# A change to a kernel

A Trainium2 kernel in raw Bass. Each change is traced through the code before it is run; then its result is given, and at the end why.

## The inputs

From the reference program:

~~~python
kernel_name = 'mk_gnn_resnorm_d4_gnn_r32_5c7e2c'
~~~

The reference program's inputs, by name, type and shape:

~~~text
x: float32 [3125, 96]
src: int32 [103125]
dst: int32 [103125]
edge_attr_96: float32 [103125, 96]
edge_weight: float32 [103125]
L0_gnn_weight: float32 [96, 96]
L0_gnn_bias: float32 [96]
L1_gnn_W1: float32 [96, 96]
L1_gnn_b1: float32 [96]
L1_gnn_W2: float32 [96, 96]
L1_gnn_b2: float32 [96]
L1_gnn_W3: float32 [96, 96]
L1_gnn_b3: float32 [96]
L2_gnn_W1: float32 [96, 96]
L2_gnn_b1: float32 [96]
L2_gnn_W2: float32 [96, 96]
L2_gnn_b2: float32 [96]
L2_gnn_gn1_w: float32 [96]
L2_gnn_gn1_b: float32 [96]
L2_gnn_gn1_a: float32 [96]
L2_gnn_gn2_w: float32 [96]
L2_gnn_gn2_b: float32 [96]
L2_gnn_gn2_a: float32 [96]
L3_gnn_Wq: float32 [96, 96]
L3_gnn_bq: float32 [96]
L3_gnn_Wk: float32 [96, 96]
L3_gnn_bk: float32 [96]
L3_gnn_We: float32 [96, 96]
L3_gnn_be: float32 [96]
L3_gnn_Wv: float32 [96, 96]
L3_gnn_bv: float32 [96]
~~~

## The kernel

This version passes the check below. Parts that the changes do not touch are left out, as marked.

~~~python
from contextlib import ExitStack
import numpy as np
import concourse.bass as bass
from concourse import mybir
F32 = mybir.dt.float32
BF16 = mybir.dt.bfloat16
I32 = mybir.dt.int32
ALU = mybir.AluOpType
ACT = mybir.ActivationFunctionType
AX = mybir.AxisListType
P = 128
HALF_P = P // 2
N = 3125
D = 96
E = 103125
HEADS = 8
HD = D // HEADS
NT = -(-N // P)
NPAD = NT * P
LAST = N - (NT - 1) * P
COLS = 3136
BANK = 512
# ... lines 23 to 25 left out
PB = 5
G = 8
NG = -(-E // (P * G))
ET = NG * G
EPAD = ET * P
DUMP = NPAD * COLS
CELLS = DUMP + 2 * P * G
NPAIR = ET // 2
# ... lines 34 to 40 stand in the diff
ROUND = 16
HALF_ROUND = ROUND // 2
Q4 = 4
SPAN_Q = 32
QPARTS = 3
Q_LANES = QPARTS * SPAN_Q
NQ = ET // Q4
SLOTS = 8
ROUNDS = NQ // SLOTS
ROWW = D + HEADS
NACC = 2
Q_ROWS = NPAD + P
ACC_ROWS = NPAD + P
# ... lines 54 to 60 stand in the diff
        stack.callback(self.end)
    def end(self):
        self.nc.clear_and_free_semaphores(self.sems)
        self.nc.all_engine_barrier()
    def sb(self, name, shape, dt=F32):
        return self.stack.enter_context(self.nc.sbuf_tensor(f"{self.name}_{name}", shape, dt))
    def ps(self, name, shape):
        return self.stack.enter_context(self.nc.psum_tensor(f"{self.name}_{name}", shape, F32))
    def sem(self, name):
        self.sems.append(self.nc.alloc_semaphore(f"{self.name}_{name}"))
        return self.sems[-1]
# ... lines 72 to 85 left out
def per_feature(row):
    return row.unsqueeze(1).broadcast_to((P, NT, D))
def reaches(step, n):
# ... lines 89 to 95 stand in the diff
        zero = mem.sb("zero", [P, COLS])
        w = mem.sb("w", [P, ET])
        rest = mem.sb("rest", [P, ET])
# ... lines 99 to 101 left out
        fdst_i = mem.sb("fdst_i", [P, ET], I32)
        fsrc = mem.sb("fsrc", [P, ET])
        fdst = mem.sb("fdst", [P, ET])
# ... lines 105 to 107 left out
        before = mem.sb("before", [P, P], BF16)
# ... lines 109 to 117 left out
        loaded = mem.sem("loaded")
        zero_ready = mem.sem("zero_ready")
# ... lines 120 to 122 left out
        consts_ready = mem.sem("consts_ready")
# ... lines 124 to 130 left out
        block = ctx.enter_context(nc.Block())
# ... lines 132 to 151 left out
        def _(act):
            act.wait_ge(zero_ready, 1)
            zeros = zero[:, :].unsqueeze(1).broadcast_to((P, 2, COLS))
            rows = adj[0:DUMP, :].rearrange("(t p c) two -> t p (c two)", p=P, c=COLS)
            with act.Fori(0, NT) as t:
                act.dma_start(rows[bass.ds(t, 1)].squeeze(0).rearrange("p (a c) -> p a c", a=2),
                              zeros).then_inc(zeroed, 16)
            act.dma_start(adj[DUMP:CELLS, :].rearrange("(p a) two -> p (a two)", p=P),
                          zero[:, 0:4 * G]).then_inc(zeroed, 16)
# ... lines 161 to 212 left out
        @block.vector
        def _(dve):
# ... lines 215 to 220 stand in the diff
            dve.drain()
            nc.vector.scalar_tensor_tensor(fkey[:], fsrc[:], float(COLS), fdst[:], ALU.mult, ALU.add).then_inc(flat_keys, 1)
            dve.wait_ge(consts_ready, 2)
# ... lines 224 to 294 left out
def first_pass(nc, x_nm, adj, adj_count, adj_weight, x, agg):
    ctx = ExitStack()
    with ctx:
        mem = Phase(nc, ctx, "first_pass")
# ... lines 299 to 306 left out
        loaded = mem.sem("loaded")
# ... lines 308 to 315 left out
        block = ctx.enter_context(nc.Block())
# ... lines 317 to 377 left out
        def _(dve):
# ... lines 379 to 401 left out
            with dve.Fori(1, NT // 2) as i:
                for s in range(2):
                    scale(2 * i + s, s, i)
# ... lines 405 to 416 stand in the diff
        lo2 = mem.sb("lo2", [P, ET, 2], BF16)
        place2 = mem.sb("place2", [P, ET, 2], BF16)
# ... lines 419 to 426 stand in the diff
        place_of = mem.sb("place_of", [P, PLACES], BF16)
# ... lines 428 to 443 stand in the diff
        hot_ready = mem.sem("hot_ready")
        parts_ready = mem.sem("parts_ready")
# ... lines 446 to 449 left out
        weights_stored = [mem.sem(f"weights_stored{q}") for q in range(SLOTS_B)]
# ... lines 451 to 455 left out
        osd_ready = mem.sem("osd_ready")
        block = ctx.enter_context(nc.Block())
# ... lines 458 to 483 stand in the diff
                sp.dma_start(w_blocks[b].rearrange("p (t c) -> p t c", c=LANES), strip[:, 1, :, slot(b)]).then_inc(weights_stored[b % SLOTS_B], 16)
                sp.wait_ge(converted, b + 1)
                sp.dma_start(c_blocks[b], counts[:].rearrange("p t c -> p (t c)")).then_inc(counts_stored, 16)
            for q in range(SLOTS_B):
                sp.wait_ge(weights_stored[q], 16 * -(-(NT - 1 - q) // SLOTS_B))
# ... lines 489 to 492 left out
            sp.dma_start(w_blocks[b].rearrange("p (t c) -> p t c", c=LANES), strip[:, 1, :, slot(b)]).then_inc(last_stored, 16)
            sp.wait_ge(converted, b + 1)
            sp.dma_start(c_blocks[b], counts[:].rearrange("p t c -> p (t c)")).then_inc(last_stored, 16)
# ... lines 496 to 501 stand in the diff
                    pool.wait_ge(folded, b // SLOTS_B + 1)
                    nc.gpsimd.memset(strip[:, :, :, RING:RING + REACH], 0.0).then_inc(cleared, 1)
                pool.wait_ge(converted, b + 1)
                nc.gpsimd.memset(strip[:, 0, :, slot(b)], 0.0).then_inc(cleared, 1)
                pool.wait_ge(weights_stored[b % SLOTS_B], 16 * (b // SLOTS_B + 1))
# ... lines 507 to 527 stand in the diff
                    for j in range(G):
                        for part in range(2 if j < BY_ACT else 1):
                            done = nc.scalar.activation(hot_lo[s][:, 1 + part, j, :], hot_lo[s][:, 0, j, :], ACT.Copy,
                                                        scale=parts[:, part, bass.ds(g * G + j, 1)])
                        if j % 2 == 1:
# ... lines 533 to 544 stand in the diff
            def spots(g):
                why = "the first node of the place of a tile in the reach of its four, cut off at its end"
# ... lines 547 to 553 stand in the diff
                    for u in range(2):
# ... lines 555 to 561 left out
                        for m in range(Q4):
# ... lines 563 to 571 left out
                            for part in range(3):
# ... lines 573 to 628 stand in the diff
            def same(table, g, n):
                return table[:, bass.ds(g * G, G), :].unsqueeze(2).broadcast_to((P, G, n, 2))
# ... lines 631 to 636 left out
            def places(g, s, half):
                n, m = PLACES // 2, G // 2
                table = place2[:, bass.ds(g * G + half * m, m), :].unsqueeze(2).broadcast_to((P, m, n, 2))
                row = place_of[:].rearrange("p (a two) -> p a two", two=2).unsqueeze(1).broadcast_to((P, m, n, 2))
                nc.vector.tensor_tensor(pairs(hot[s][:, half * m:(half + 1) * m, :], n), row, table, ALU.is_equal).then_inc(hot_ready, 1)
# ... lines 642 to 657 left out
            def add(q, u, at):
                cells = strip[:, :, :, bass.ds(at, REACH)]
                if reaches(q, 1):
                    dve.wait_ge(added, q)
# ... lines 662 to 674 stand in the diff
                for k in batches:
                    g, s = 4 * r - 2 + k, (k + 1) % 2
# ... lines 677 to 688 stand in the diff
                        places(g + 1, s, 0)
                    if closes and not folds:
# ... lines 691 to 697 left out
                    if more:
# ... lines 699 to 721 stand in the diff
    PASSES = 6
# ... lines 723 to 729 left out
        mem = Phase(nc, ctx, "graph_layers")
# ... lines 731 to 743 left out
        rest = [mem.sb(f"rest{s}", [P, PB, D]) for s in range(2)]
# ... lines 745 to 769 left out
        turn = [mem.ps(f"turn{s}", [P, BANK]) for s in range(2)]
        prod = [mem.ps(f"prod{s}", [P, BANK]) for s in range(2)]
        deg = [mem.ps(f"deg{s}", [P, BANK]) for s in range(2)]
        loaded = mem.sem("loaded")
        crow_loaded = mem.sem("crow_loaded")
        wrow_loaded = mem.sem("wrow_loaded")
        consts_ready = mem.sem("consts_ready")
        w_landed = [mem.sem(f"w_landed{s}") for s in range(W_SLOTS)]
        c_landed = [mem.sem(f"c_landed{s}") for s in range(C_SLOTS)]
        rest_ready = mem.sem("rest_ready")
        piece_ready = mem.sem("piece_ready")
# ... lines 781 to 827 left out
        block = ctx.enter_context(nc.Block())
# ... lines 829 to 1343 left out
        mem = Phase(nc, ctx, "first_layer_out")
# ... lines 1345 to 1347 left out
        bias = mem.sb("bias0", [P, D])
        degs = mem.sb("degs", [P, NT, 2])
        loop = mem.sb("loop", [P, NT, P])
# ... lines 1351 to 1358 left out
        loaded = mem.sem("loaded")
# ... lines 1360 to 1373 left out
        block = ctx.enter_context(nc.Block())
# ... lines 1375 to 1388 left out
        def _(act):
            act.wait_ge(xT_ps, 1)
            nc.scalar.copy(xT[:], acc[0:D, 0:NPAD]).then_inc(xT_ready, 1)
            act.wait_ge(cj_max, 1)
            nc.scalar.activation(cj[:], cj[:], ACT.Sqrt).then_inc(cj_sqrt, 1)
            act.wait_ge(var_ready, 1)
            nc.scalar.activation(sd[:], stats[2][:], ACT.Sqrt, bias=eps[:, 0:1]).then_inc(sd_ready, 1)
# ... lines 1396 to 1449 left out
def convolutions(nc, adj_count, adj_weight, weights, rows, columns, ident, x, w_deg, eps):
# ... lines 1451 to 1454 left out
    with ctx:
        mem = Phase(nc, ctx, "convolutions")
        table = mem.sb("table", [P, SLOTS, COLS])
# ... lines 1458 to 1465 left out
        zero = mem.sb("zero2", [P, BANK], BF16)
# ... lines 1467 to 1475 left out
        loaded = mem.sem("loaded")
# ... lines 1477 to 1496 left out
        block = ctx.enter_context(nc.Block())
# ... lines 1498 to 1593 left out
        def _(dve):
# ... lines 1595 to 1609 left out
            for k in range(PASSES):
# ... lines 1611 to 1623 left out
                    def finish(b):
                        if k < W_PASSES - 1:
                            nc.vector.scalar_tensor_tensor(tiles(g, b), tiles(tmp, b), 0.0,
                                                           dis[:, PB * b:PB * (b + 1)].unsqueeze(2).broadcast_to((P, PB, D)),
                                                           ALU.max, ALU.mult).then_inc(g_ready, 1)
                        else:
                            nc.vector.tensor_tensor(tiles(tmp, b), tiles(tmp, b), tiles(x, b), ALU.add)
# ... lines 1631 to 1672 left out
                for h, (lo, hi) in enumerate(((0, HALF), (HALF, N))):
                    dve.wait_ge(relu_ready, 2 * n + h + 1)
                    nc.vector.tensor_tensor(agg[:, lo:hi], agg[:, lo:hi], xT[:, lo:hi], ALU.add).then_inc(hT_ready, 1)
# ... lines 1676 to 1682 left out
                else:
                    dve.wait_ge(turned_ps, 3)
                    nc.vector.tensor_copy(by_bank(tmp), node_major(acc)).then_inc(turned_read, 1)
                    dve.drain()
                    nc.vector.tensor_tensor(tmp[:], tmp[:], x[:], ALU.add)
# ... lines 1688 to 1751 stand in the diff
            nc.vector.tensor_scalar(lane[:], lane[:], 1.0 / QPARTS, -1.0 / QPARTS, ALU.mult, ALU.add)
            dve.drain()
            nc.vector.tensor_scalar(lane[:], lane[:], 12582912.0, None, ALU.add)
            dve.drain()
# ... lines 1756 to 1799 stand in the diff
        mem = Phase(nc, ctx, "attention_tables")
# ... lines 1801 to 1803 left out
        zero = mem.sb("tzero", [P, D])
        acc = mem.ps("acc3", [P, 4 * BANK])
        loaded = mem.sem("loaded")
# ... lines 1807 to 1812 left out
        block = ctx.enter_context(nc.Block())
        H = 4 * BANK // P
        @block.sync
        def _(sp):
            sp.dma_start(wkvq[0:D, :], kvq_w).then_inc(loaded, 16)
            sp.dma_start(wkvq[D:D + 1, :], kvq_b).then_inc(loaded, 16)
            sp.wait_ge(ones_ready, 1)
            sp.dma_start(q_dram[NPAD:Q_ROWS, :], zero[:]).then_inc(tables_stored, 16)
            sp.wait_ge(kvq_read[0], NT // 2 + 1)
            sp.wait_ge(kvq_read[1], NT // 2)
            sp.dma_start(kv_dram.rearrange("(t p) c -> p t c", p=P), kvq[:, :, 0:2 * D]).then_inc(tables_stored, 16)
            sp.dma_start(q_dram[0:NPAD, :].rearrange("(t p) c -> p t c", p=P), kvq[:, :, 2 * D:3 * D]).then_inc(tables_stored, 16)
            sp.wait_ge(tables_stored, 48)
        @block.scalar
        def _(act):
            act.wait_ge(xT_ps, 1)
            nc.scalar.copy(xT[0:D, 0:H * P], acc[0:D, 0:H * P]).then_inc(xT_ready, 1)
            act.wait_ge(xT_ps, 2)
            nc.scalar.copy(xT[0:D, H * P:NPAD], acc[0:D, 0:NPAD - H * P]).then_inc(xT_ready, 1)
            for t in range(0, NT, 2):
                act.wait_ge(kvq_ps, t + 1)
                at = (t % 4) * BANK
                nc.scalar.copy(kvq[:, t, :], acc[:, at:at + 3 * D]).then_inc(kvq_read[0], 1)
# ... lines 1836 to 1853 left out
        def _(dve):
            nc.vector.memset(zero[:], 0.0)
            nc.vector.memset(xT[D:D + 1, :], 1.0).then_inc(ones_ready, 1)
            for t in range(1, NT, 2):
                dve.wait_ge(kvq_ps, t + 1)
                at = (t % 4) * BANK
                nc.vector.tensor_copy(kvq[:, t, :], acc[:, at:at + 3 * D]).then_inc(kvq_read[1], 1)
# ... lines 1861 to 1863 left out
        mem = Phase(nc, ctx, "attention_windowed")
        iota_i = mem.sb("viota_i", [P, SPAN_Q], I32)
        iota = mem.sb("viota", [P, SPAN_Q])
# ... lines 1867 to 1890 left out
        loaded = mem.sem("loaded")
        iota_ready = mem.sem("iota_ready")
# ... lines 1893 to 1895 left out
        src_ready = mem.sem("src_ready")
# ... lines 1897 to 1908 left out
        tile_ready = mem.sem("tile_ready")
# ... lines 1910 to 1914 left out
        block = ctx.enter_context(nc.Block())
# ... lines 1916 to 2159 left out
        mem = Phase(nc, ctx, "attention_general")
# ... lines 2161 to 2164 left out
        before = mem.sb("abefore", [P, P])
        zero = mem.sb("azero", [P, 26 * ROWW])
# ... lines 2167 to 2185 left out
        loaded = mem.sem("loaded")
        consts_ready = mem.sem("consts_ready")
        zero_ready = mem.sem("zero_ready")
# ... lines 2189 to 2202 left out
        block = ctx.enter_context(nc.Block())
# ... lines 2204 to 2380 left out
        mem = Phase(nc, ctx, "attention_out")
# ... lines 2382 to 2391 left out
        block = ctx.enter_context(nc.Block())
        @block.sync
        def _(sp):
            sp.wait_ge(out_ready, 1)
            sp.dma_start(out[0:(NT - 1) * P, :].rearrange("(t p) d -> p t d", p=P), result[:, 0:NT - 1, :]).then_inc(out_stored, 16)
            sp.dma_start(out[(NT - 1) * P:N, :], result[0:LAST, NT - 1, :]).then_inc(out_stored, 16)
            sp.wait_ge(out_stored, 32)
        @block.scalar
        def _(act):
            act.wait_ge(var_ready, 1)
            nc.scalar.activation(sd[:], stats[2][:], ACT.Sqrt, bias=eps[:, 0:1]).then_inc(sd_ready, 1)
# ... lines 2403 to 2415 left out
def build(nc, a):
    def dram(name, shape):
        return nc.dram_tensor(name, shape, F32).ap()
    adj = dram("adj", [CELLS, 2])
    adj_count = dram("adj_count", [NPAD, COLS])
    adj_weight = dram("adj_weight", [NPAD, COLS])
    key_dram = dram("key_dram", [EPAD])
    dstf_dram = dram("dstf_dram", [EPAD])
    kv_dram = dram("kv_dram", [NPAD, 2 * D])
    q_dram = dram("q_dram", [Q_ROWS, D])
    sums_dram = [dram(f"sums_dram{i}", [ACC_ROWS, ROWW]) for i in range(NACC)]
    q3_dram = nc.dram_tensor("q3_dram", [N + P, QPARTS * D], BF16).ap()
    w_blocks = dram("w_blocks", [NT, P, NT * LANES])
    c_blocks = nc.dram_tensor("c_blocks", [NT, P, NT * P], BF16).ap()
    columns = [a[f"L2_gnn_{k}"] for k in ("b1", "gn1_w", "gn1_b", "gn1_a", "b2", "gn2_w", "gn2_b", "gn2_a")]
    with (
        nc.sbuf_tensor("ident", [P, P], F32) as ident,
        nc.sbuf_tensor("eps", [P, 2], F32) as eps,
        nc.sbuf_tensor("src_i", [P, ET], I32) as src_i,
        nc.sbuf_tensor("dst_i", [P, ET], I32) as dst_i,
        nc.sbuf_tensor("rel", [P, ET], F32) as rel,
        nc.sbuf_tensor("minus_node", [P, NQ], F32) as minus_node,
        nc.sbuf_tensor("first_node", [1, NQ], I32) as first_node,
        nc.sbuf_tensor("in_reach", [1, ET], I32) as in_reach,
        nc.sbuf_tensor("is_sorted", [1, 1], I32) as is_sorted,
# ... lines 2441 to 2466 stand in the diff
                convolutions(nc, adj_count, adj_weight,
                             [a[k] for k in ("L1_gnn_W1", "L1_gnn_W2", "L1_gnn_W3", "L2_gnn_W1", "L2_gnn_W2")],
                             [a[k] for k in ("L1_gnn_b1", "L1_gnn_b2", "L1_gnn_b3")], columns, ident, x, w_deg, eps)
                attention_tables(nc, a["kvq_w"], a["kvq_b"], kv_dram, q_dram, ident, x)
                with nc.sbuf_tensor("total_all", [P, NT, ROWW], F32) as total:
# ... lines 2472 to 2501 left out
    for name, value in given.items():
# ... lines 2503 to 2506 left out
    for name, value in arrays.items():
# ... lines 2508 to 2512 left out
~~~

## The check

Each version is built for the chip and then run in the instruction-level simulator with its race detector on. The run must end, and the outputs must be finite and agree with the reference within bounds. A version can fail by a data race, a semaphore race, a deadlock, NaN or inf, wrong values, a read of memory that it has not written, or a refusal by the build. The simulator fills memory that was never written with NaN and refuses most reads of bytes that still belong to an earlier tile.

## Change 1, to the kernel above

~~~diff
--- before.py
+++ after.py
@@ -34,7 +34,6 @@
 WINDOW = 8
 REACH = 20
 PLACES = NT * WINDOW
-CENTRE = PLACES // 2
 LANES = N // NT
 SLOTS_B = 4
 RING = SLOTS_B * LANES
@@ -54,7 +53,7 @@
 LN_EPS = 1e-5
 GN_EPS = 1e-5
 assert NG % 2 == 1 and NT % 5 == 0 and NQ - SLOTS * ROUNDS == 2 and CELLS < 1 << 24
-assert CENTRE <= 256 and NT * REACH <= BANK and LANES * NT == N and LANES + 2 < P and (NPAIR + HALF_ROUND - 1) // ROUND == NT and (NT - 1) % SLOTS_B == 0
+assert PLACES <= 256 and NT * REACH <= BANK and LANES * NT == N and LANES + 2 < P and (NPAIR + HALF_ROUND - 1) // ROUND == NT and (NT - 1) % SLOTS_B == 0
 class Phase:
     def __init__(self, nc, stack, name):
         self.nc, self.stack, self.name, self.sems = nc, stack, name, []
@@ -89,7 +88,7 @@
     return not isinstance(step, int) or step >= n
 def later(i, s, n):
     return i + (s + n) // SLOTS, (s + n) % SLOTS
-def build_adjacency(nc, key, w_cols, src_flat, dst_flat, key_dram, dstf_dram, adj):
+def build_adjacency(nc, key, dst_i, w_cols, src_flat, dst_flat, key_dram, dstf_dram, adj):
     ctx = ExitStack()
     with ctx:
         mem = Phase(nc, ctx, "build_adjacency")
@@ -215,6 +214,10 @@
             nc.vector.memset(zero[:], 0.0).then_inc(zero_ready, 1)
             nc.vector.memset(one[:], 1.0)
             nc.vector.memset(wv[:, :, 0:2], 1.0)
+            nc.vector.tensor_copy(rest[:], dst_i[:])
+            dve.drain()
+            nc.vector.scalar_tensor_tensor(key[:], key[:], float(COLS), rest[:], ALU.mult, ALU.add)
+            dve.drain()
             dve.wait_ge(loaded, 48)
             nc.vector.tensor_copy(fsrc[:], fsrc_i[:])
             nc.vector.tensor_copy(fdst[:], fdst_i[:])
@@ -405,12 +408,11 @@
             scale(NT - 1, 0, NT // 2)
             dve.wait_ge(tiles_done, NT)
             nc.vector.tensor_copy(agg[0:D + 2, HALF:N], acc[0:D + 2, HALF:N])
-def add_edges(nc, src_i, key, dst_f, first_node, in_reach, w_cols, x_lanes, ident, ci, x, w_blocks, c_blocks, last_stored):
+def add_edges(nc, key, dst_f, ring_col, in_reach, parts, hi_f, strip, x_lanes, ident, ci, x, w_blocks, c_blocks, last_stored):
     ctx = ExitStack()
     with ctx:
         mem = Phase(nc, ctx, "add_edges")
         counts = mem.sb("counts", [P, NT, P], BF16)
-        strip = mem.sb("strip", [P, 2, NT, RING + REACH])
         hot_lo = [mem.sb(f"hot_lo{s}", [P, 4, G, P], BF16) for s in range(2)]
         hot = [mem.sb(f"hot{s}", [P, G, PLACES], BF16) for s in range(2)]
         hot_hi = [mem.sb(f"hot_hi{s}", [P, G, NT + 1], BF16) for s in range(2)]
@@ -419,8 +421,6 @@
         third2 = mem.sb("third2", [P, ET, 2], BF16)
         middle2 = mem.sb("middle2", [P, ET, 2], BF16)
         hi = mem.sb("hi", [P, ET], BF16)
-        hi_f = mem.sb("hi_f", [P, ET])
-        parts = mem.sb("parts", [P, 2, ET])
         piece = mem.sb("piece", [P, ET], BF16)
         iota_i = mem.sb("iota_i", [P, PLACES], I32)
         lane_of = mem.sb("lane_of", [P, LANES + 1], BF16)
@@ -428,16 +428,17 @@
         tile_of = mem.sb("tile_of", [P, NT + 1], BF16)
         nought = mem.sb("nought", [1, P], BF16)
         noughts = mem.sb("noughts", [1, NT * REACH], BF16)
-        zero = mem.sb("zero", [P, 1])
-        start = mem.sb("start", [1, NQ])
-        turn = mem.sb("turn", [1, NQ])
-        ring_col = mem.sb("ring_col", [1, NQ], I32)
         ps_four = [mem.ps(f"ps_four{s}", [P, 2, BANK]) for s in range(2)]
         ps_odeg = mem.ps("ps_odeg", [P, NT + 1])
-        loaded = mem.sem("loaded")
         x_loaded = mem.sem("x_loaded")
         iota_ready = mem.sem("iota_ready")
-        zero_ready = mem.sem("zero_ready")
+        rows_ready = mem.sem("rows_ready")
+        tile_ready = mem.sem("tile_ready")
+        hi_f_ready = mem.sem("hi_f_ready")
+        hi_ready = mem.sem("hi_ready")
+        rest_ready = mem.sem("rest_ready")
+        piece_ready = mem.sem("piece_ready")
+        middle_ready = mem.sem("middle_ready")
         noughts_ready = mem.sem("noughts_ready")
         strip_clear = mem.sem("strip_clear")
         lo_ready = mem.sem("lo_ready")
@@ -458,26 +459,20 @@
         LAST_ROUND = NT
         BY_ACT = G // 2
         CONVERT_AT = (5, 7, 8, 10, 11)
-        def rounds(eng, body, written_out=False):
-            body(0, 0, range(2, 4))
-            if written_out:
-                for r in range(1, LAST_ROUND):
-                    body(r, r % SLOTS_B, range(4))
-                body(LAST_ROUND, LAST_ROUND % SLOTS_B, range(NG - (4 * LAST_ROUND - 2)))
-                return
-            for r in range(1, 5):
-                body(r, r % SLOTS_B, range(4))
-            with eng.Fori(1, (LAST_ROUND - 1) // SLOTS_B) as i:
-                for q in range(SLOTS_B):
-                    body(SLOTS_B * i + (q + 1), (q + 1) % SLOTS_B, range(4))
-            body(LAST_ROUND, LAST_ROUND % SLOTS_B, range(NG - (4 * LAST_ROUND - 2)))
+        def rounds(eng, body, apart):
+            body(0, range(2, 4))
+            for r in range(1, apart):
+                body(r, range(4))
+            if apart < LAST_ROUND:
+                with eng.Fori(apart, LAST_ROUND) as r:
+                    body(r, range(4))
+            body(LAST_ROUND, range(NG - (4 * LAST_ROUND - 2)))
         def slot(q):
             return slice((q % SLOTS_B) * LANES, (q % SLOTS_B + 1) * LANES)
         def is_last(g):
             return isinstance(g, int) and g == NG - 1
         @block.sync
         def _(sp):
-            sp.dma_start(parts[:, 0, :], w_cols).then_inc(loaded, 16)
             sp.dma_start(x[0:LANES], x_lanes).then_inc(x_loaded, 16)
             for b in range(NT - 1):
                 sp.wait_ge(block_done, b + 1)
@@ -496,6 +491,9 @@
         @block.gpsimd
         def _(pool):
             nc.gpsimd.iota(iota_i[:], pattern=[[1, PLACES]], base=0, channel_multiplier=0).then_inc(iota_ready, 1)
+            nc.gpsimd.memset(nought[:], 0.0).then_inc(noughts_ready, 1)
+            nc.gpsimd.memset(noughts[:], 0.0).then_inc(noughts_ready, 1)
+            pool.wait_ge(hi_f_ready, 1)
             nc.gpsimd.memset(strip[:, :, :, slot(2).start:RING + REACH], 0.0).then_inc(strip_clear, 1)
             for b in range(NT - 2):
                 if b % SLOTS_B == 0:
@@ -507,21 +505,28 @@
                 nc.gpsimd.memset(strip[:, 1, :, slot(b)], 0.0).then_inc(cleared, 1)
         @block.scalar
         def _(act):
-            act.wait_ge(zero_ready, 1)
-            for q in range(2):
-                for table in range(2):
-                    nc.scalar.activation(strip[:, table, :, slot(q)], zero[:].unsqueeze(2).broadcast_to((P, NT, LANES)),
-                                         ACT.Copy).then_inc(strip_clear, 1)
-            def convert(r, rm, n):
+            act.wait_ge(iota_ready, 1)
+            nc.scalar.activation(lane_of[:], iota_i[:, 0:LANES + 1], ACT.Copy).then_inc(rows_ready, 1)
+            act.wait_ge(rest_ready, 1)
+            nc.scalar.activation(piece[:], parts[:, 2, :], ACT.Copy).then_inc(piece_ready, 1)
+            nc.scalar.activation(tile_of[:], iota_i[:, 0:NT + 1], ACT.Copy).then_inc(rows_ready, 1)
+            nc.scalar.activation(place_of[:], iota_i[:], ACT.Copy).then_inc(rows_ready, 1)
+            act.wait_ge(hi_f_ready, 1)
+            nc.scalar.activation(hi[:], hi_f[:], ACT.Copy).then_inc(hi_ready, 1)
+            act.wait_ge(piece_ready, 1)
+            nc.scalar.activation(parts[:, 1, :], piece[:], ACT.Copy).then_inc(middle_ready, 1)
+            nc.scalar.activation(middle2[:], piece[:].unsqueeze(2).broadcast_to((P, ET, 2)), ACT.Copy).then_inc(middle_ready, 1)
+            act.wait_ge(middle_ready, 1)
+            def convert(r, n):
                 if n == 0:
                     act.wait_ge(block_done, r - 1)
                     if reaches(r, 3):
                         act.wait_ge(counts_stored, 16 * (r - 2))
                 some = slice(n * NT // 5, (n + 1) * NT // 5)
-                done = nc.scalar.activation(counts[:, some, 0:LANES], strip[:, 0, some, slot(rm + 2)], ACT.Copy)
+                done = nc.scalar.activation(counts[:, some, 0:LANES], strip[:, 0, some, bass.ds((r + 2) % SLOTS_B * LANES, LANES)], ACT.Copy)
                 if n == 4:
                     done.then_inc(converted, 1)
-            def body(r, rm, batches):
+            def body(r, batches):
                 for k in batches:
                     g, s = 4 * r - 2 + k, k % 2
                     act.wait_ge(lo_ready, g + 1)
@@ -533,12 +538,12 @@
                             done.then_inc(parts_ready, 1)
                             u = 4 * k + j // 2
                             if u in CONVERT_AT and reaches(r, 2):
-                                convert(r, rm, CONVERT_AT.index(u))
-            rounds(act, body)
+                                convert(r, CONVERT_AT.index(u))
+            rounds(act, body, 3)
             act.wait_ge(odeg_ready, 1)
             nc.scalar.activation(ci[:], ci[:], ACT.Sqrt).then_inc(osd_ready, 1)
             for n in range(5):
-                convert(LAST_ROUND + 1, (LAST_ROUND + 1) % SLOTS_B, n)
+                convert(LAST_ROUND + 1, n)
         @block.tensor
         def _(pe):
             pe.wait_ge(noughts_ready, 2)
@@ -547,7 +552,7 @@
                 _, at = nc.values_load_multi_w_load_instructions(in_reach[0:1, bass.ds(G * g, G)], engines=(mybir.EngineType.PE,), min_val=0,
                                                                  max_val=REACH - WINDOW, skip_runtime_bounds_check_because=why)
                 return at
-            def body(r, rm, batches):
+            def body(r, batches):
                 for k in batches:
                     g, s = 4 * r - 2 + k, k % 2
                     at = spots(g)
@@ -573,56 +578,20 @@
                                 last = nc.tensor.matmul(cells[:, 1], hot_lo[s][:, 1 + part, e, :], hot[s][:, e, :],
                                                         start=False, stop=m == Q4 - 1 and part == 2)
                         last.then_inc(multiplied, 1)
-            rounds(pe, body)
+            rounds(pe, body, 1)
         @block.vector
         def _(dve):
-            nc.vector.memset(zero[:], 0.0).then_inc(zero_ready, 1)
-            nc.vector.memset(nought[:], 0.0).then_inc(noughts_ready, 1)
-            nc.vector.memset(noughts[:], 0.0).then_inc(noughts_ready, 1)
-            nc.vector.tensor_copy(key[:], src_i[:])
-            nc.vector.tensor_copy(start[:], first_node[:])
-            nc.vector.memset(turn[:], 0.0)
+            nc.vector.tensor_scalar(hi_f[:], hi_f[:], 12582912.0, None, ALU.subtract).then_inc(hi_f_ready, 1)
+            nc.vector.tensor_tensor(parts[:, 2, :], parts[:, 2, :], parts[:, 3, :].bitcast(BF16)[:, 0:ET], ALU.subtract).then_inc(rest_ready, 1)
             for s in range(2):
                 nc.vector.memset(hot_lo[s][:, 0, :, LANES + 1:P], 0.0)
-            nc.vector.memset(counts[:], 0.0)
-            dve.wait_ge(iota_ready, 1)
-            nc.vector.tensor_copy(lane_of[:], iota_i[:, 0:LANES + 1])
-            nc.vector.tensor_copy(tile_of[:], iota_i[:, 0:NT + 1])
-            nc.vector.tensor_scalar(place_of[:], iota_i[:], -float(CENTRE), None, ALU.add)
-            dve.drain()
-            nc.vector.tensor_scalar(hi_f[:], key[:], 1.0 / LANES, -0.496, ALU.mult, ALU.add)
+            nc.vector.memset(counts[:, :, LANES:P], 0.0)
+            dve.drain()
             for s in range(2):
                 nc.vector.memset(hot_lo[s][:, 0, :, LANES + 1:LANES + 2], 1.0)
-            for j in range(1, -(-(N + 8) // RING)):
-                dve.drain()
-                nc.vector.scalar_tensor_tensor(turn[:], start[:], float(j * RING), turn[:], ALU.is_ge, ALU.add)
-                if j == 1:
-                    nc.vector.tensor_scalar(hi_f[:], hi_f[:], 12582912.0, None, ALU.add)
-                if j == 2:
-                    nc.vector.tensor_scalar(hi_f[:], hi_f[:], 12582912.0, None, ALU.subtract)
-            dve.drain()
-            nc.vector.scalar_tensor_tensor(start[:], turn[:], -float(RING), start[:], ALU.mult, ALU.add)
+            dve.wait_ge(hi_f_ready, 1)
             nc.vector.scalar_tensor_tensor(lo2[:], hi_f[:].unsqueeze(2).broadcast_to((P, ET, 2)), -float(LANES),
                                            key[:].unsqueeze(2).broadcast_to((P, ET, 2)), ALU.mult, ALU.add)
-            nc.vector.tensor_copy(hi[:], hi_f[:])
-            dve.drain()
-            nc.vector.tensor_copy(ring_col[:], start[:])
-            nc.vector.scalar_tensor_tensor(dst_f[:], hi_f[:], float(WINDOW), dst_f[:], ALU.mult, ALU.add)
-            dve.wait_ge(loaded, 16)
-            nc.vector.tensor_copy(piece[:], parts[:, 0, :])
-            dve.drain()
-            nc.vector.tensor_scalar(place2[:], dst_f[:].unsqueeze(2).broadcast_to((P, ET, 2)), -float(CENTRE), None, ALU.add)
-            nc.vector.tensor_tensor(parts[:, 1, :], parts[:, 0, :], piece[:], ALU.subtract)
-            dve.drain()
-            nc.vector.tensor_copy(parts[:, 0, :], piece[:])
-            dve.drain()
-            nc.vector.tensor_copy(piece[:], parts[:, 1, :])
-            dve.drain()
-            nc.vector.tensor_copy(middle2[:], piece[:].unsqueeze(2).broadcast_to((P, ET, 2)))
-            nc.vector.tensor_tensor(third2[:], parts[:, 1, :].unsqueeze(2).broadcast_to((P, ET, 2)),
-                                    piece[:].unsqueeze(2).broadcast_to((P, ET, 2)), ALU.subtract)
-            dve.drain()
-            nc.vector.tensor_copy(parts[:, 1, :], piece[:])
             dve.drain()
             def pairs(a, n):
                 return a.rearrange("p g (a two) -> p g a two", two=2)
@@ -662,13 +631,15 @@
                 dve.wait_ge(multiplied, q + 1)
                 nc.vector.tensor_tensor(cells, cells, ps_four[u][:, :, 0:NT * REACH].rearrange("p c (t n) -> p c t n", n=REACH),
                                         ALU.add).then_inc(added, 1)
-            def finish(r, rm):
-                loop = strip[0:LANES, 1, bass.ds(r - 2, 1), slot(rm + 2)].squeeze(1)
+            def finish(r):
+                loop = strip[0:LANES, 1, bass.ds(r - 2, 1), slot(r + 2)].squeeze(1)
                 nc.vector.tensor_tensor(loop, loop, ident[0:LANES, 0:LANES], ALU.add).then_inc(block_done, 1)
             def fold(r):
                 nc.vector.tensor_tensor(strip[:, :, :, 0:REACH], strip[:, :, :, 0:REACH], strip[:, :, :, RING:RING + REACH],
                                         ALU.add).then_inc(folded, 1)
-            def body(r, rm, batches):
+            def body(r, batches):
+                if r == 1:
+                    dve.wait_ge(strip_clear, 1)
                 if reaches(r, 3):
                     dve.wait_ge(cleared, 2 * (r - 2) + (r - 3) // SLOTS_B + 1)
                 ats = columns(4 * r - 2 + batches[0], 2 * len(batches))
@@ -677,12 +648,12 @@
                     more = not is_last(g)
                     at = ats[2 * (k - batches[0]):]
                     closes = k == 0 and reaches(r, 2)
-                    folds = closes and rm == 2
+                    folds = closes and r % SLOTS_B == 2
                     if more:
                         lanes(g + 1, s)
                     if closes and not folds:
                         dve.wait_ge(added, 2 * g)
-                        finish(r, rm)
+                        finish(r)
                     if more:
                         tiles(g + 1, s)
                         third(g + 1, s)
@@ -699,23 +670,31 @@
                         places(g + 1, s, 1)
                     if folds:
                         dve.wait_ge(folded, (r - 2) // SLOTS_B + 1)
-                        finish(r, rm)
+                        finish(r)
                         dve.wait_ge(block_done, r - 1)
                     add(2 * g + 1, 1, at[1])
+            dve.wait_ge(rows_ready, 3)
             lanes(0, 0)
+            nc.vector.scalar_tensor_tensor(place2[:], hi_f[:].unsqueeze(2).broadcast_to((P, ET, 2)), float(WINDOW),
+                                           dst_f[:].unsqueeze(2).broadcast_to((P, ET, 2)), ALU.mult, ALU.add)
+            dve.wait_ge(hi_ready, 1)
             tiles(0, 0)
+            dve.wait_ge(piece_ready, 1)
+            nc.vector.tensor_tensor(third2[:], parts[:, 2, :].unsqueeze(2).broadcast_to((P, ET, 2)),
+                                    piece[:].unsqueeze(2).broadcast_to((P, ET, 2)), ALU.subtract)
+            dve.drain()
             third(0, 0)
+            places(0, 0, 0)
+            dve.wait_ge(middle_ready, 2)
             middle(0, 0)
-            places(0, 0, 0)
             places(0, 0, 1)
-            dve.wait_ge(strip_clear, 5)
-            rounds(dve, body, written_out=True)
+            rounds(dve, body, LAST_ROUND)
             dve.wait_ge(odeg_ps, 1)
             nc.vector.tensor_scalar(ci[:], ps_odeg[:, 0:NT], 1.0, None, ALU.max).then_inc(odeg_ready, 1)
             dve.wait_ge(added, NQ)
             fold(LAST_ROUND + 1)
             dve.wait_ge(folded, (LAST_ROUND - 1) // SLOTS_B + 1)
-            finish(LAST_ROUND + 1, (LAST_ROUND + 1) % SLOTS_B)
+            finish(LAST_ROUND + 1)
             dve.wait_ge(osd_ready, 1)
             nc.vector.reciprocal(ci[:], ci[:])
 def graph_layers(nc, w_blocks, c_blocks, weights, rows, columns, kvq_w, kvq_b, kv_dram, q3_dram, ident, ci, x, eps, last_stored):
@@ -1688,64 +1667,121 @@
                     dve.drain()
                     layer_norm(nc, dve, stats, tmp, x, mean, sd, var_ready, sd_ready, 2)
                     dve.drain()
-def examine_edges(nc, src_i, dst_i, dst_cols, src_cols, dst_flat, dstf_dram, key, dst_f, rel, minus_node, first_node, in_reach, is_sorted, ident, eps):
+def examine_edges(nc, src_i, dst_i, dst_cols, src_cols, dst_flat, w_cols, dstf_dram, key, dst_f, rel, minus_node, first_node,
+                  in_reach, is_sorted, parts, hi_f, ring_col, strip, ident, eps):
     ctx = ExitStack()
     with ctx:
         mem = Phase(nc, ctx, "examine_edges")
-        srcf = mem.sb("srcf", [P, ET])
         fdst_i = mem.sb("fdst_i", [P, ET], I32)
         fdst = mem.sb("fdst", [P, ET])
         lane_i = mem.sb("lane_i", [P, 1], I32)
         lane = mem.sb("lane", [P, 1])
+        zero = mem.sb("zero", [P, 1])
         block_i = mem.sb("block_i", [P, NT + 2, 2 * ROUND], I32)
         block_f = mem.sb("block_f", [P, NT + 2, 2 * ROUND])
         ones = mem.sb("wones", [P, P])
-        first = mem.sb("first", [P, ET])
-        slack = mem.sb("slack", [P, 7, ET])
-        least = mem.sb("least", [P, 7])
-        outside = mem.sb("outside", [P, 7])
+        steps = mem.sb("steps", [P, NQ])
+        reach = mem.sb("reach", [P, ET])
+        in_block = mem.sb("in_block", [P, ET])
+        repeat = mem.sb("repeat", [P, ET - 2])
+        off_block = mem.sb("off_block", [P, ET])
+        middle = mem.sb("middle", [P, 1])
+        least = mem.sb("least", [P, 1])
+        turn = mem.sb("turn", [1, NQ])
+        start = mem.sb("start", [1, NQ])
+        most = mem.sb("most", [P, 3])
+        limit = mem.sb("limit", [P, 3])
+        outside = mem.sb("outside", [P, 4])
+        verdict = mem.sb("verdict", [1, 1])
         ps_first = mem.ps("ps_first", [P, 2 * BANK])
-        ps_out = mem.ps("ps_out", [1, 7])
-        loaded = mem.sem("loaded")
+        ps_out = mem.ps("ps_out", [1, 4])
+        dst_loaded = mem.sem("dst_loaded")
+        src_loaded = mem.sem("src_loaded")
+        flat_loaded = mem.sem("flat_loaded")
+        w_loaded = mem.sem("w_loaded")
         lane_ready = mem.sem("lane_ready")
-        consts_ready = mem.sem("consts_ready")
+        zero_ready = mem.sem("zero_ready")
+        block_ready = mem.sem("block_ready")
+        block_f_ready = mem.sem("block_f_ready")
+        ident_ready = mem.sem("ident_ready")
         dst_ready = mem.sem("dst_ready")
-        flat_loaded = mem.sem("flat_loaded")
+        src_ready = mem.sem("src_ready")
+        middle_ready = mem.sem("middle_ready")
+        in_block_ready = mem.sem("in_block_ready")
+        off_block_ready = mem.sem("off_block_ready")
         flat_ready = mem.sem("flat_ready")
         flat_stored = mem.sem("flat_stored")
         first_ps = mem.sem("first_ps")
+        steps_ready = mem.sem("steps_ready")
+        reach_ready = mem.sem("reach_ready")
+        high_ready = mem.sem("high_ready")
         outside_ready = mem.sem("outside_ready")
         out_ps = mem.sem("out_ps")
         block = ctx.enter_context(nc.Block())
         @block.sync
         def _(sp):
-            sp.dma_start(dst_i[:], dst_cols).then_inc(loaded, 16)
-            sp.dma_start(src_i[:], src_cols).then_inc(loaded, 16)
+            sp.dma_start(dst_i[:], dst_cols).then_inc(dst_loaded, 16)
+            sp.dma_start(src_i[:], src_cols).then_inc(src_loaded, 16)
             sp.dma_start(fdst_i[:], dst_flat).then_inc(flat_loaded, 16)
+            sp.dma_start(parts[:, 2, :], w_cols).then_inc(w_loaded, 16)
             sp.wait_ge(flat_ready, 1)
             sp.dma_start(dstf_dram.rearrange("(p a) -> p a", p=P), fdst[:]).then_inc(flat_stored, 16)
             sp.wait_ge(flat_stored, 16)
         @block.gpsimd
         def _(pool):
+            nc.gpsimd.memset(zero[:], 0.0).then_inc(zero_ready, 1)
+            nc.gpsimd.memset(middle[:], 0.5 - LANES).then_inc(middle_ready, 1)
             nc.gpsimd.iota(lane_i[:], pattern=[[1, 1]], base=0, channel_multiplier=1).then_inc(lane_ready, 1)
-            nc.gpsimd.iota(block_i[:], pattern=[[LANES, NT + 2], [0, 2 * ROUND]], base=-LANES, channel_multiplier=0)
+            nc.gpsimd.iota(block_i[:], pattern=[[LANES, NT + 2], [0, 2 * ROUND]], base=-LANES, channel_multiplier=0).then_inc(block_ready, 1)
             nc.gpsimd.memset(ident[:], 0.0)
             pool.drain()
             nc.gpsimd.affine_select(out=ident[:], in_=ident[:], compare_op=ALU.not_equal, fill=1.0, base=0,
-                                    pattern=[[-1, P]], channel_multiplier=1).then_inc(consts_ready, 1)
+                                    pattern=[[-1, P]], channel_multiplier=1).then_inc(ident_ready, 1)
+        @block.scalar
+        def _(act):
+            def clear(table, q):
+                nc.scalar.activation(strip[:, table, :, q * LANES:(q + 1) * LANES],
+                                     zero[:].unsqueeze(2).broadcast_to((P, NT, LANES)), ACT.Copy)
+            act.wait_ge(block_ready, 1)
+            nc.scalar.activation(block_f[:], block_i[:], ACT.Copy).then_inc(block_f_ready, 1)
+            act.wait_ge(dst_loaded, 16)
+            nc.scalar.activation(first_node[:], dst_i[0:1, :].rearrange("p (q k) -> p q k", k=Q4)[:, :, 0], ACT.Copy)
+            act.wait_ge(src_loaded, 16)
+            nc.scalar.activation(key[:], src_i[:], ACT.Copy).then_inc(src_ready, 1)
+            act.wait_ge(middle_ready, 1)
+            act.wait_ge(in_block_ready, 1)
+            nc.scalar.activation(off_block[:], in_block[:], ACT.Abs, bias=middle[:]).then_inc(off_block_ready, 1)
+            act.wait_ge(flat_loaded, 16)
+            nc.scalar.activation(fdst[:], fdst_i[:], ACT.Copy).then_inc(flat_ready, 1)
+            act.wait_ge(w_loaded, 16)
+            nc.scalar.activation(parts[:, 3, :].bitcast(BF16)[:, 0:ET], parts[:, 2, :], ACT.Copy).then_inc(high_ready, 1)
+            act.wait_ge(zero_ready, 1)
+            clear(0, 0)
+            act.wait_ge(steps_ready, 1)
+            nc.scalar.activation(minus_node[:], steps[:], ACT.Identity, scale=-1.0, bias=lane[:])
+            clear(1, 0)
+            act.wait_ge(reach_ready, 1)
+            nc.scalar.activation(in_reach[:], reach[0:1], ACT.Copy)
+            clear(0, 1)
+            clear(1, 1)
+            act.wait_ge(high_ready, 1)
+            nc.scalar.activation(parts[:, 0, :], parts[:, 3, :].bitcast(BF16)[:, 0:ET], ACT.Copy)
         @block.tensor
         def _(pe):
             pe.wait_ge(dst_ready, 1)
             nc.tensor.matmul(ps_first[:, 0:BANK], ones[0:1, :], dst_f[0:1, 0:BANK], start=True, stop=True)
             nc.tensor.matmul(ps_first[:, BANK:ET], ones[0:1, :], dst_f[0:1, BANK:ET], start=True, stop=True).then_inc(first_ps, 1)
-            pe.wait_ge(outside_ready, 1)
+            pe.wait_ge(outside_ready, 2)
             nc.tensor.matmul(ps_out[:], ones[:, 0:1], outside[:], start=True, stop=True).then_inc(out_ps, 1)
         @block.vector
         def _(dve):
+            def by_four(row):
+                return row.rearrange("p (q k) -> p q k", k=Q4)
             nc.vector.memset(ones[:], 1.0)
             nc.vector.memset(eps[:, 0:1], LN_EPS)
             nc.vector.memset(eps[:, 1:2], GN_EPS)
-            nc.vector.memset(slack[:], 0.0)
+            for n, value in enumerate((LANES - 0.5, -1.0, WINDOW - 1.0)):
+                nc.vector.memset(limit[:, n:n + 1], value)
             dve.wait_ge(lane_ready, 1)
             nc.vector.tensor_copy(lane[:], lane_i[:])
             dve.drain()
@@ -1756,44 +1792,42 @@
             nc.vector.tensor_scalar(lane[:], lane[:], 12582912.0, None, ALU.subtract)
             dve.drain()
             nc.vector.tensor_scalar(lane[:], lane[:], -1.0, None, ALU.mult)
-            dve.wait_ge(loaded, 32)
-            nc.vector.tensor_copy(srcf[:], src_i[:])
+            dve.wait_ge(dst_loaded, 16)
             nc.vector.tensor_copy(dst_f[:], dst_i[:]).then_inc(dst_ready, 1)
-            dve.wait_ge(flat_loaded, 16)
-            nc.vector.tensor_copy(fdst[:], fdst_i[:]).then_inc(flat_ready, 1)
-            dve.wait_ge(consts_ready, 1)
-            nc.vector.tensor_copy(block_f[:], block_i[:])
+            dve.wait_ge(dst_ready, 1)
+            nc.vector.tensor_tensor(repeat[:], dst_f[:, 0:ET - 2], dst_f[:, 2:ET], ALU.subtract)
+            nc.vector.tensor_scalar(turn[:], by_four(dst_f[0:1])[:, :, 0], 1.0 / RING, -0.499, ALU.mult, ALU.add)
+            dve.wait_ge(block_f_ready, 1)
+            nc.vector.tensor_tensor(in_block[:], dst_f[:], block_f[:].rearrange("p w k -> p (w k)")[:, ROUND:ROUND + ET], ALU.subtract).then_inc(in_block_ready, 1)
+            nc.vector.tensor_scalar(turn[:], turn[:], 12582912.0, None, ALU.add)
+            nc.vector.tensor_reduce(most[:, 1:2], repeat[:], AX.X, ALU.max)
+            nc.vector.tensor_scalar(turn[:], turn[:], 12582912.0, None, ALU.subtract)
+            dve.drain()
+            nc.vector.scalar_tensor_tensor(ring_col[:], turn[:], -float(RING), by_four(dst_f[0:1])[:, :, 0], ALU.mult, ALU.add)
+            dve.wait_ge(off_block_ready, 1)
+            nc.vector.tensor_reduce(most[:, 0:1], off_block[:], AX.X, ALU.max)
             dve.wait_ge(first_ps, 1)
-            nc.vector.tensor_copy(first[:], ps_first[:, 0:ET])
-            dve.drain()
-            nc.vector.scalar_tensor_tensor(key[:], srcf[:], float(COLS), dst_f[:], ALU.mult, ALU.add)
-            steps = first[:].rearrange("p (q k) -> p q k", k=Q4)[:, :, 0]
-            nc.vector.tensor_copy(first_node[:], steps[0:1])
-            nc.vector.tensor_scalar(minus_node[:], steps, -1.0, lane[:], ALU.mult, ALU.add)
-            nc.vector.tensor_tensor(rel[:].rearrange("p (q k) -> p q k", k=Q4), dst_f[:].rearrange("p (q k) -> p q k", k=Q4),
-                                    steps.unsqueeze(2).broadcast_to((P, NQ, Q4)), ALU.subtract)
-            nc.vector.tensor_tensor(slack[:, 0, :], dst_f[:], first[:], ALU.subtract)
-            nc.vector.tensor_tensor(slack[:, 1, 0:ET - 1], first[:, 1:ET], dst_f[:, 0:ET - 1], ALU.subtract)
-            nc.vector.tensor_tensor(slack[:, 3, :].rearrange("p (q k) -> p q k", k=Q4), first[:].rearrange("p (q k) -> p q k", k=Q4),
-                                    steps.unsqueeze(2).broadcast_to((P, NQ, Q4)), ALU.subtract)
-            nc.vector.tensor_tensor(slack[:, 4, :], dst_f[:], block_f[:].rearrange("p w k -> p (w k)")[:, ROUND:ROUND + ET], ALU.subtract)
-            nc.vector.scalar_tensor_tensor(slack[:, 6, 2:ET], dst_f[:, 2:ET], -1.0, dst_f[:, 0:ET - 2], ALU.add, ALU.subtract)
-            dve.drain()
-            nc.vector.tensor_scalar(in_reach[:], slack[0:1, 3, :], float(REACH - WINDOW), None, ALU.min)
-            nc.vector.tensor_scalar(slack[:, 2, :], slack[:, 3, :], -float(REACH - WINDOW), 0.0, ALU.add, ALU.max)
-            nc.vector.tensor_scalar(slack[:, 5, :], slack[:, 4, :], -1.0, 2.0 * LANES - 1.0, ALU.mult, ALU.add)
-            dve.drain()
-            nc.vector.tensor_tensor(dst_f[:], slack[:, 0, :], slack[:, 2, :], ALU.add)
-            dve.drain()
-            nc.vector.tensor_scalar(slack[:, 2, :], dst_f[:], -1.0, WINDOW - 1.0, ALU.mult, ALU.add)
-            dve.drain()
-            nc.vector.tensor_reduce(least[:], slack[:], AX.X, ALU.min)
-            dve.drain()
-            nc.vector.tensor_scalar(outside[:], least[:], 0.0, None, ALU.is_lt).then_inc(outside_ready, 1)
+            nc.vector.tensor_copy(steps[:], by_four(ps_first[:, 0:ET])[:, :, 0]).then_inc(steps_ready, 1)
+            dve.wait_ge(steps_ready, 1)
+            nc.vector.tensor_tensor(by_four(reach[:]), by_four(ps_first[:, 0:ET]), steps[:].unsqueeze(2).broadcast_to((P, NQ, Q4)), ALU.subtract)
+            nc.vector.tensor_tensor(by_four(rel[:]), by_four(dst_f[:]), steps[:].unsqueeze(2).broadcast_to((P, NQ, Q4)), ALU.subtract)
+            dve.drain()
+            nc.vector.tensor_scalar(reach[:], reach[:], 0.0, float(REACH - WINDOW), ALU.max, ALU.min).then_inc(reach_ready, 1)
+            dve.wait_ge(reach_ready, 1)
+            nc.vector.tensor_tensor(dst_f[:], rel[:], reach[:], ALU.subtract)
+            dve.drain()
+            nc.vector.tensor_reduce(most[:, 2:3], dst_f[:], AX.X, ALU.max)
+            nc.vector.tensor_reduce(least[:], dst_f[:], AX.X, ALU.min)
+            dve.drain()
+            nc.vector.tensor_tensor(outside[:, 0:3], most[:], limit[:], ALU.is_gt).then_inc(outside_ready, 1)
+            nc.vector.tensor_scalar(outside[:, 3:4], least[:], 0.0, None, ALU.is_lt).then_inc(outside_ready, 1)
+            dve.wait_ge(src_ready, 1)
+            nc.vector.tensor_scalar(hi_f[:], key[:], 1.0 / LANES, -0.496, ALU.mult, ALU.add)
             dve.wait_ge(out_ps, 1)
-            nc.vector.reduce_sum(least[0:1, 0:1], ps_out[:], axis=AX.X)
-            dve.drain()
-            nc.vector.tensor_scalar(is_sorted[:], least[0:1, 0:1], 0.5, None, ALU.is_lt)
+            nc.vector.reduce_sum(verdict[:], ps_out[:], axis=AX.X)
+            dve.drain()
+            nc.vector.tensor_scalar(is_sorted[:], verdict[:], 0.5, None, ALU.is_lt)
+            nc.vector.tensor_scalar(hi_f[:], hi_f[:], 12582912.0, None, ALU.add)
 def attention_tables(nc, kvq_w, kvq_b, kv_dram, q_dram, ident, x):
     ctx = ExitStack()
     with ctx:
@@ -2441,26 +2475,29 @@
         nc.sbuf_tensor("key", [P, ET], F32) as key,
         nc.sbuf_tensor("dst_f", [P, ET], F32) as dst_f,
         nc.sbuf_tensor("ci", [P, NT], F32) as ci,
+        nc.sbuf_tensor("x", [P, NT, D], F32) as x,
+        ExitStack() as until_added,
     ):
-        examine_edges(nc, src_i, dst_i, a["dst_cols"], a["src_cols"], a["dst_flat"], dstf_dram, key, dst_f, rel, minus_node, first_node, in_reach, is_sorted,
-                      ident, eps)
+        strip = until_added.enter_context(nc.sbuf_tensor("strip", [P, 2, NT, RING + REACH], F32))
+        parts = until_added.enter_context(nc.sbuf_tensor("parts", [P, 4, ET], F32))
+        hi_f = until_added.enter_context(nc.sbuf_tensor("hi_f", [P, ET], F32))
+        ring_col = until_added.enter_context(nc.sbuf_tensor("ring_col", [1, NQ], I32))
+        examine_edges(nc, src_i, dst_i, a["dst_cols"], a["src_cols"], a["dst_flat"], a["w_cols"], dstf_dram, key, dst_f, rel, minus_node, first_node,
+                      in_reach, is_sorted, parts, hi_f, ring_col, strip, ident, eps)
         in_order = nc.values_load(is_sorted[0:1, 0:1], min_val=0, max_val=1)
         with nc.If(in_order == 1):
-            with nc.sbuf_tensor("x", [P, NT, D], F32) as x:
-                last_stored = nc.alloc_semaphore("last_stored")
-                add_edges(nc, src_i, key, dst_f, first_node, in_reach, a["w_cols"], a["x_lanes"], ident, ci, x, w_blocks, c_blocks, last_stored)
-                graph_layers(nc, w_blocks, c_blocks,
-                             [a[k] for k in ("L0_gnn_weight", "L1_gnn_W1", "L1_gnn_W2", "L1_gnn_W3", "L2_gnn_W1", "L2_gnn_W2")],
-                             [a[k] for k in ("L0_gnn_bias", "L1_gnn_b1", "L1_gnn_b2", "L1_gnn_b3")], columns, a["kvq_w"], a["kvq_b"],
-                             kv_dram, q3_dram, ident, ci, x, eps, last_stored)
-                attention_windowed(nc, a["attr_T"], a["we"], src_i, rel, minus_node, first_node, dstf_dram, kv_dram, q3_dram,
-                                   ident, x, eps, a["out"])
+            last_stored = nc.alloc_semaphore("last_stored")
+            add_edges(nc, key, dst_f, ring_col, in_reach, parts, hi_f, strip, a["x_lanes"], ident, ci, x, w_blocks, c_blocks, last_stored)
+            until_added.close()
+            graph_layers(nc, w_blocks, c_blocks,
+                         [a[k] for k in ("L0_gnn_weight", "L1_gnn_W1", "L1_gnn_W2", "L1_gnn_W3", "L2_gnn_W1", "L2_gnn_W2")],
+                         [a[k] for k in ("L0_gnn_bias", "L1_gnn_b1", "L1_gnn_b2", "L1_gnn_b3")], columns, a["kvq_w"], a["kvq_b"],
+                         kv_dram, q3_dram, ident, ci, x, eps, last_stored)
+            attention_windowed(nc, a["attr_T"], a["we"], src_i, rel, minus_node, first_node, dstf_dram, kv_dram, q3_dram,
+                               ident, x, eps, a["out"])
         with nc.Else():
-            build_adjacency(nc, key, a["w_cols"], a["src_flat"], a["dst_flat"], key_dram, dstf_dram, adj)
-            with (
-                nc.sbuf_tensor("x_all", [P, NT, D], F32) as x,
-                nc.sbuf_tensor("w_deg", [P, NT], F32) as w_deg,
-            ):
+            build_adjacency(nc, key, dst_i, a["w_cols"], a["src_flat"], a["dst_flat"], key_dram, dstf_dram, adj)
+            with nc.sbuf_tensor("w_deg", [P, NT], F32) as w_deg:
                 with nc.sbuf_tensor("agg", [P, NPAD], F32) as agg:
                     first_pass(nc, a["x_nm"], adj, adj_count, adj_weight, x, agg)
                     first_layer_out(nc, a["L0_gnn_weight"], a["L0_gnn_bias"], ident, adj_weight, x, agg, w_deg, eps)
~~~

### Trace

1. The diff, in order.
 - Constants: CENTRE goes; the assert now tests PLACES.
 - `build_adjacency`: takes `dst_i`, and builds `key` in place through `rest`.
 - `add_edges`: `strip`, `parts`, `hi_f` and `ring_col` become arguments. Semaphores `rows_ready`, `hi_f_ready`, `hi_ready`, `rest_ready`, `piece_ready` and `middle_ready` are added. `rounds` loops on a register, from 3 on scalar and from 1 on tensor. Clears and casts move between engines.
 - `examine_edges`: slack rows become `most`, `least` and `limit`; a scalar program is added; `parts[:, 2, :]` is loaded here.
 - `build`: `x` is allocated early, and `until_added` holds four tensors above it.

2. Constants. NT = 25, LANES = 125, RING = 500, NG = 101, ET = 808, NQ = 202, PLACES = 200. The assert 200 <= 256 holds, and bf16 holds integers up to 256 exactly. `place2` = 8·hi_f + dst_f against `place_of` 0..199 is the old comparison without the shift.

3. Space in `add_edges`. Globals with `x` are about 31 KB, `strip` 104,000 B, `parts` 12,928 B, `hi_f` 3,232 B, `ring_col` 808 B, locals about 49 KB. The sum is near 201,000 B, against roughly 212,992 B usable by the Trainium skill's SBUF page. It fits by more than 5 KiB.

4. Is the sortedness test unchanged where the phase needs it? `off_block` = |in_block + 0.5 − 125|, and above 124.5 fails, so 0..249 is accepted as before. `repeat` above −1 is the old `dst[t+2] − 1 − dst[t] < 0`. `dst_f = rel − reach` with reach clipped to 0..12 equals the old value wherever first ≥ step. The old rows comparing neighbouring tiles go, but for input that satisfied them the verdict is the same.

5. Do the `examine_edges` waits form a cycle? Scalar makes `block_f` first; vector waits `block_f_ready` and makes `in_block`; scalar waits `in_block_ready` and makes `off_block`; vector waits that, then `first_ps`, then increments `steps_ready`. Tensor needs only `dst_ready`, then `outside_ready` at 2, which two vector instructions supply. Scalar's later waits (`steps_ready`, `reach_ready`) are met by vector instructions that wait on scalar only for `block_f_ready` and `off_block_ready`, which scalar raises before those waits. There is no cycle.

6. Overwrites there. Vector rewrites `dst_f` after `wait_ge(first_ps, 1)`, so the tensor reads are finished. `lane` is finished ahead of `steps_ready`, with drains between, before scalar uses it as a bias. `reach` goes to scalar after `reach_ready` and is not rewritten afterwards. `ps_first` is the only PSUM input of its instructions.

7. The `turn` chain on vector:
 `tensor_scalar(turn[:], by_four(dst_f[0:1])…, 1.0 / RING, -0.499…)`, then `wait_ge(block_f_ready, 1)`, then the `in_block` tensor_tensor, then `tensor_scalar(turn[:], turn[:], 12582912.0, None, ALU.add)`, then the reduce into `most[:, 1:2]`, then the subtract on `turn`, then a drain.
 What orders the first write of `turn` before the add's read? `block_f_ready` is raised by scalar for `block_f`, and scalar has not waited on any `turn` write. `in_block_ready` is raised but not waited on by vector here. No drain stands until after the subtract. So both read-after-writes rest on queue order and one instruction between. The Trainium skill's VectorE page says the pipeline flush does not make a same-engine read-after-write safe; it also says that one intervening Vector operation removed the stale read in measurement. Silicon values would therefore be right, but no explicit edge exists.

8. Does the kernel elsewhere rely on intervening instructions? In `body`, `lanes(g + 1, s)` stands between the last add and `finish`, yet `dve.wait_ge(added, 2 * g)` is written. `add` itself waits `added` at q. The old `turn` loop drained every trip. In the new text, `dst_ready`, `steps_ready`, `reach_ready` and `hi_f_ready` are each waited on by the engine that raises them. The `turn` chain, and `repeat` read by its reduce with three operations between, are the exceptions. If the detector demands an explicit edge, these are unordered accesses.

9. Values of that chain: dst 499 gives 0.499 and rounds to 0; 500 gives 0.501 and rounds to 1. The ring columns are right when the reads see the writes.

10. `add_edges` preparation. Vector subtracts into `hi_f`, then forms the rest in `parts[:, 2]`. Scalar rounds it to `piece`, copies it to `parts[:, 1]` and `middle2`; vector forms `third2` after `piece_ready`. `parts[:, 0]` and the bf16 half were written by scalar in the earlier phase. Vector waits `rows_ready` 3, `hi_ready` 1, `piece_ready` 1 and `middle_ready` 2, all reached without needing later vector work. `place2` is drained before `places(0, 0, 0)`.

11. Strip clears. Scalar cleared columns 0..249 in `examine_edges`; Pool clears 250..519. Round 0 has g = 0, 1, tiles 0..15, whose window allows dst up to 124, so the add ends before column 144. Round 1 can reach column 268, and `if r == 1: dve.wait_ge(strip_clear, 1)` precedes its adds. Columns 125..127 of `counts` are set by vector, and the store follows `converted`, which followed `block_done`.

12. Register loops. Scalar starts its loop at r = 3, where `reaches(r, 3)` is true in fact; r = 24 is its last trip and 25 is static. `bass.ds((r + 2) % SLOTS_B * LANES, LANES)` gives slots 1 at r = 3, 2 at r = 4, 2 at r = 24. Whether a register expression accepts `%` is not shown by other printed lines. Tensor starts at r = 1 with g = 2, so queue index 4; its waits are left out.

13. Release of `strip`. `last_stored` covers DMAs still reading `strip[:, 1, :, slot(24)]` and `counts` when the phase ends. Before, `counts` lay at 0..6,399 above `x` and table 1 of `strip` at 58,400..110,399. Now table 1 lies at 52,000..103,999, and `counts` above 120,968. `until_added.close()` hands those bytes to `graph_layers`. A DMA's completion semaphore shows that it has finished, so a compute writer there must be ordered after these DMAs, as by a wait on `last_stored`. Those lines are left out, so which tensors now cover the bytes is open.

14. The unsorted branch. `key` now holds the source until vector multiplies it, with drains after `rest` and after the product. Readers of `key` are in left-out lines; the branch runs only for input that fails the test.

15. Weighing. No wrong value, cycle or space fault was found. The weak places are the `turn` and `repeat` reads without a wait or drain, met in the first phase, then the moved source bytes of the `last_stored` DMAs, and the `%` on a register. All but the `%` are ordering faults. The forecast is a data race, with considerable doubt, since intervening operations and unseen waits may cover them.

Verdict before the run: it fails with a data race (chance of passing: 45 in 100).

### Result

The version failed with a data race.

~~~text
RaceCondition: Single-core race (core 0)
READ(examine_edges_turn) without proper synchronization with prior op WRITE(examine_edges_turn) which is DVE instruction #14, but this READ is only synchronized with DVE instructions through #12.
Prior Instruction I-125 : DVE TensorScalarPtr out=[dt.float32@examine_edges_turn_set:[[202, 1], [1, 202]]] in=[dt.float32@dst_f_set:[[808, 1], [4, 202]], 0.002, -0.499] op0=AluOpType.mult reverse0=False op1=AluOpType.add reverse1=False apply_transpose=False is_tensor_scalar_addr=False is_scalar_tensor_tensor=False is_tensor_tensor_scan=False negate_second_output=False 
Current Instruction I-128 : DVE TensorScalarPtr out=[dt.float32@examine_edges_turn_set:[[202, 1], [1, 202]]] in=[dt.float32@examine_edges_turn_set:[[202, 1], [1, 202]], 12582912] op0=AluOpType.add reverse0=False op1=AluOpType.bypass reverse1=False apply_transpose=False is_tensor_scalar_addr=False is_scalar_tensor_tensor=False is_tensor_tensor_scan=False negate_second_output=False 
~~~

## Trying a fix

Step 7 found this fault. Instruction #12 is the `dst_f` copy behind `dst_ready`, #14 the first write of `turn`, I-128 the add of 12582912.0. `block_f_ready` orders neither. A drain before the add also covers `repeat`; a second covers the subtract.

~~~diff
--- before.py
+++ after.py
@@ -1800,6 +1800,8 @@
             dve.wait_ge(block_f_ready, 1)
             nc.vector.tensor_tensor(in_block[:], dst_f[:], block_f[:].rearrange("p w k -> p (w k)")[:, ROUND:ROUND + ET], ALU.subtract).then_inc(in_block_ready, 1)
+            dve.drain()
             nc.vector.tensor_scalar(turn[:], turn[:], 12582912.0, None, ALU.add)
             nc.vector.tensor_reduce(most[:, 1:2], repeat[:], AX.X, ALU.max)
+            dve.drain()
             nc.vector.tensor_scalar(turn[:], turn[:], 12582912.0, None, ALU.subtract)
             dve.drain()
~~~

Each read of `turn`, and the reduce over `repeat`, now follows a drain after its write. The drains add no semaphore count and no bytes, and vector waits on nothing new, so no cycle arises. The main risk is a second fault hidden behind this early one: the moved source bytes of the `last_stored` DMAs may meet a writer in `graph_layers` that does not wait. Passing is somewhat likelier than not. Chance of passing: 66 in 100.

The patched version passed the check.

The run confirms that the two drains together close the reported race and that no second fault shows in the simulator; the patched version was not run on a chip. Neither drain was tested alone. The patch cures the fault and keeps the rest of the change. The forecast's `last_stored` risk rested on left-out lines of `graph_layers` and did not show.

## Why change 1 failed

The rule that decides the case comes from the message: queue order plus an intervening vector operation is not synchronization for the checker. Before the change, the removed `turn` loop had `dve.drain()` at the head of every trip, so each in-place step followed a drain.

The VectorE page says the pipeline flush does not make a same-engine read-after-write safe, but that one intervening DVE op removed the stale read in its measurements. One operation stands in each `turn` gap here, so harm on a chip is unclear; not run.

The trace in hindsight. The forecast was right. Step 7 decided it: it found both unordered reads of `turn`, and the message names the first. Step 8's condition, "If the detector demands an explicit edge", is settled: it does. Step 7 goes too far in "Silicon values would therefore be right": a stale read that went away in a measurement is no guarantee for this chain.

Step 13's byte ranges hold: `counts` is 25 × 128 × 2 = 6,400 B and each table of `strip` 25 × 520 × 4 = 52,000 B, and the old code allocated `counts` first, so table 1 then lay at 58,400..110,399.

Step 13's `last_stored` doubt rested on left-out lines, and step 12's doubt about `%` on the lack of a printed example. The patched version keeps both and passes the simulator.

To carry over. When a chain of in-place vector steps is interleaved with other vector work in place of drains, check that a drain, or a wait that can pass only after the write has completed, stands between each write and the next read; a wait on another engine's unrelated semaphore does not count.
